# A change to a kernel

A Trainium2 kernel in raw Bass. Each change is traced through the code before it is run; then its result is given, and at the end why.

## The inputs

The reference program's inputs, by name, type and shape:

~~~text
x: float32 [625, 256]
src: int32 [20000]
dst: int32 [20000]
L0_gnn_W_l: float32 [256, 256]
L0_gnn_W_r: float32 [256, 256]
L0_gnn_b_r: float32 [256]
L0_mix_Wqkv: float32 [768, 256]
L0_mix_bqkv: float32 [768]
L0_mix_Wproj: float32 [256, 256]
L0_mix_bproj: float32 [256]
L0_mix_temperature: float32 [1, 8, 1, 1]
L0_ffn_W1: float32 [256, 1024]
L0_ffn_b1: float32 [1024]
L0_ffn_Wg: float32 [1024, 8]
L0_ffn_bg: float32 [8]
L0_ffn_Wd: float32 [8, 1024, 256]
L0_ffn_bd: float32 [8, 256]
~~~

## The kernel

This version passes the check below. Parts that the changes do not touch are left out, as marked.

~~~python
from contextlib import ExitStack
import concourse.bass as bass
from concourse import mybir
F32 = mybir.dt.float32
F16 = mybir.dt.float16
BF16 = mybir.dt.bfloat16
I32 = mybir.dt.int32
U32 = mybir.dt.uint32
ALU = mybir.AluOpType
ACT = mybir.ActivationFunctionType
AX = mybir.AxisListType
P = 128
LN_EPS = 1e-5
NORM_EPS = 1e-12
def gps_layer(nc, x, src, dst, w_qkv, b_qkv, w_lr, b_r, w_proj, b_proj, temp,
              w1, b1, wg, bg, wd, bd, rows_sorted, out):
    N, C = x.shape
    TP = 125
    T = N // TP
    KC = C // P
    NCH = src.shape[1]
    GC = 10
    NG = NCH // GC
    OHW = TP * (T - 1) + P
    H = temp.shape[1]
    D = C // H
    HG = P // D
    SC2 = float(D) ** 0.5
    SC = SC2 ** 0.5
    HID = w1.shape[2]
    KH = HID // P
    E = bg.shape[1]
    HALF = [(0, (N + 1) // 2), ((N + 1) // 2, N)]
    HW = HALF[0][1]
    BANK = 512
    SPLIT = [(0, BANK), (BANK, N)]
    assert N == T * TP and NG * GC == NCH and NG % 2 == 0 and H == 2 * HG
    with ExitStack() as ctx:
        def sb(name, shape, dt=F32):
            return ctx.enter_context(nc.sbuf_tensor(name, shape, dt))
        def sem(name):
            return ctx.enter_context(nc.semaphore(name))
        ps = ctx.enter_context(nc.psum_tensor("ps", [P, 8, BANK], F32))
        psf = ps[:, :, :].rearrange("p b n -> p (b n)")
        x_sb = sb("x_sb", [TP, T, C])
        src_i = sb("src_i", [TP, NCH], I32)
        dst_i = sb("dst_i", [TP, NCH], I32)
        wqkv_sb = sb("wqkv_sb", [P, KC, 3 * C])
        bqkv_sb = sb("bqkv_sb", [1, 3 * C])
        wlr_sb = sb("wlr_sb", [P, KC, 2 * C])
        wproj_sb = sb("wproj_sb", [P, KC, C])
        br_sb = sb("br_sb", [TP, C])
        bproj_sb = sb("bproj_sb", [TP, C])
        temp_sb = sb("temp_sb", [TP, H])
        w1_sb = sb("w1_sb", [P, KC, HID])
# ... lines 56 to 58 left out
        WD = E * KH * C
        OH = 2 * 2 * GC * OHW // 2
        BIG = 2 * KH * N
        LATE = -(-(OH - BIG) // (KH * C))
# ... lines 63 to 66 left out
        ident = sb("ident", [P, P])
        blk = sb("blk", [P, P])
        identh = sb("identh", [P, P], F16)
        node_ids = sb("node_ids", [TP, OHW], F16)
        ids_m1 = sb("ids_m1", [TP, OHW], F16)
        ones_c = sb("ones_c", [P, P])
# ... lines 73 to 77 left out
        src_f = sb("src_f", [TP, NCH])
        dst_f = sb("dst_f", [TP, NCH])
# ... lines 80 to 84 left out
        at_sb = sb("at_sb", [P, T * N])
        qk_sb = sb("qk_sb", [P, 2560])
        oh = mem[0:TP, WD + BIG - OH:WD + BIG].bitcast(BF16).rearrange("p (b w j n) -> p b w j n", b=2, w=2, j=GC)
# ... lines 88 to 93 left out
        RW = rows_sorted.shape[1]
        row = sb("row", [TP, T, RW])
        x2 = row[:, :, 0:C]
        x2n = row[:, :, C:2 * C]
        selp = row[:, :, 2 * C:2 * C + E]
        node = row[:, :, 2 * C + E]
        bn = sb("bn", [TP, T, 6])
        mv = sb("mv", [TP, T, 2])
        rstd = sb("rstd", [TP, T])
        xn = x2n
        xnT = sb("xnT", [P, KC, N])
        xb = sb("xb", [TP, T, C])
        qk = qk_sb[0:TP, :].rearrange("p (t c) -> p t c", t=T)
        sq = at_sb[0:TP, 0:T * 2 * C].rearrange("p (t c) -> p t c", t=T)
# ... lines 108 to 111 left out
        MA = sb("MA", [P, 2, P])
        ks = sb("ks", [P, 2])
        vs = sb("vs", [P, 2])
        NGB = 4
        g = qk_sb[0:TP, 0:NGB * 2 * HW].rearrange("p (b i n) -> p b i n", b=NGB, i=2)
        yT = sb("yT", [P, 2, N])
        uq = yT
        AT = at_sb[0:TP, :].rearrange("p (s n) -> p s n", s=T)
        cnt = sb("cnt", [TP, T])
        x2nT = xnT
        lg = sb("lg", [TP, T, E])
        mx = sb("mx", [TP, T])
        ex = sb("ex", [TP, T, E])
        se = sb("se", [TP, T])
# ... lines 126 to 131 left out
        pos_f = sb("pos_f", [TP, T])
# ... lines 133 to 141 left out
        in_bqkv = sem("in_bqkv")
# ... lines 143 to 149 left out
        pool_const = sem("pool_const")
# ... lines 151 to 153 left out
        flag_sum = sem("flag_sum")
        flags_ready = sem("flags_ready")
        oh_ready = sem("oh_ready")
        steps_ready = sem("steps_ready")
        half_ready = sem("half_ready")
        st_ps = sem("st_ps")
        A_left = sem("A_left")
        st_copied_a = sem("st_copied_a")
        st_copied_v = sem("st_copied_v")
        hl_ready = sem("hl_ready")
        oh_free = sem("oh_free")
        var_ready = sem("var_ready")
        std_ready = sem("std_ready")
        xn_ready = sem("xn_ready")
        xT_ps = sem("xT_ps")
        xT_ready = sem("xT_ready")
        qkv_ps = sem("qkv_ps")
        qkv_copied = sem("qkv_copied")
# ... lines 172 to 189 left out
        rp_ps = sem("rp_ps")
        x2_ready = sem("x2_ready")
# ... lines 192 to 200 left out
        rows_back = sem("rows_back")
        esum_ps = sem("esum_ps")
        eflags_ready = sem("eflags_ready")
        selT_ps = sem("selT_ps")
# ... lines 205 to 209 left out
        AW = TP + 1
        def a_block(s, t):
            return ps[:, s, AW * t:AW * (t + 1)] if t < 4 else ps[:, 5 + s // 4, AW * (s % 4):AW * (s % 4 + 1)]
        def count_parts():
            for s in range(T):
                yield tiles(AT[:, s, 0:4 * TP]), ps[0:TP, s, 0:4 * AW].rearrange("p (t n) -> p t n", n=AW)
            yield AT[:, 0:4, 4 * TP:N], ps[0:TP, 5, 0:4 * AW].rearrange("p (t n) -> p t n", n=AW)
            yield AT[:, 4, 4 * TP:N], ps[0:TP, 6, 0:AW]
        ACT_STEPS = (5, 6)
        def wide(b):
            return psf[:, BANK * b:BANK * b + T * P].rearrange("p (t n) -> p t n", n=P)[:, :, 0:TP]
        def wide_h(b):
            return ps[:, b, :].bitcast(F16)[:, 0:T * P].rearrange("p (t n) -> p t n", n=P)[:, :, 0:TP]
        ST_BANKS = (6, 7, 4, 5)
        def tiles(row):
            return row.rearrange("p (t n) -> p t n", n=TP)
        units = [(hg, hf, m, pr) for hg in range(2) for hf in range(2) for m in range(T) for pr in range(2)]
        SLOTS = 3
        block = ctx.enter_context(nc.Block())
        @block.sync
        def _(sp):
            sp.dma_start(src_i[:, :], src).then_inc(in_e, 16)
            sp.dma_start(dst_i[:, :], dst).then_inc(in_e, 16)
            sp.dma_start(wqkv_sb[:, :, :], w_qkv).then_inc(in_wqkv, 16)
            sp.dma_start(bqkv_sb[:, :], b_qkv).then_inc(in_bqkv, 16)
            sp.dma_start(wlr_sb[:, :, :], w_lr).then_inc(in_wlr, 16)
            sp.dma_start(br_sb[:, :], b_r.partition_broadcast(TP)).then_inc(in_bias, 16)
            sp.dma_start(bproj_sb[:, :], b_proj.partition_broadcast(TP)).then_inc(in_bias, 16)
            sp.dma_start(temp_sb[:, :], temp.partition_broadcast(TP)).then_inc(in_bias, 16)
            sp.dma_start(wproj_sb[:, :, :], w_proj).then_inc(in_wproj, 16)
            sp.dma_start(w1_sb[:, :, :], w1).then_inc(in_w1, 16)
            sp.dma_start(b1_sb[:, :], b1).then_inc(in_gate, 16)
            sp.dma_start(wg_sb[:, :, :], wg).then_inc(in_gate, 16)
            sp.dma_start(bg_sb[:, :], bg.partition_broadcast(TP)).then_inc(in_gate, 16)
            sp.dma_start(bd_sb[:, :], bd).then_inc(in_bd, 16)
            for e in range(E):
                if e == E - LATE:
                    sp.wait_ge(A_done, 1)
                sp.dma_start(wd_sb[:, e, :, :], wd[:, e, :, :]).then_inc(in_wd, 16)
            sp.wait_ge(rows_sent, 16 * T)
            sp.dma_start(row[:, :, :], rows_sorted.rearrange("(t p) c -> p t c", p=TP)).then_inc(rows_back, 16)
        @block.gpsimd
        def _(pool):
            made = [0]
            def step(ins):
                made[0] += 1
                ins.then_inc(pool_chain, 1)
                pool.wait_ge(pool_chain, made[0])
# ... lines 258 to 269 left out
            step(nc.gpsimd.tensor_copy(identh[:, :], ident[:, :]))
            nc.gpsimd.memset(zeros[:, :], 0.0).then_inc(pool_const, 1)
            step(nc.gpsimd.iota(erank[:, :], pattern=[[-1, E]], base=E, channel_multiplier=0,
                                allow_small_or_imprecise_dtypes=True))
# ... lines 274 to 280 left out
            step(nc.gpsimd.affine_select(out=tri[:, :], in_=tri[:, :], compare_op=ALU.is_gt, fill=0.0,
                                         base=0, pattern=[[1, TP]], channel_multiplier=-1))
            nc.gpsimd.memset(z[:, :, C:C + 1], 1.0).then_inc(pool_const, 1)
            pool.wait_ge(in_x, 16)
            pool.wait_ge(in_bias, 48)
# ... lines 286 to 289 left out
            nc.gpsimd.iota(node, pattern=[[TP, T]], base=0, channel_multiplier=1,
                           allow_small_or_imprecise_dtypes=True).then_inc(pool_const, 1)
            for t in range(T):
                pool.wait_ge(scales_ready, 1)
# ... lines 294 to 301 left out
                ins.then_inc(hl_ready, 1)
            pool.wait_ge(pool_const, 3)
            pool.wait_ge(pos_ready, 1)
            for t in range(T):
                nc.gpsimd.indirect_dma_start(rows_sorted, bass.IndirectOffsetOnAxis(pos[:, t:t + 1], 0),
                                             row[:, t, :], None).then_inc(rows_sent, 16)
            for t in range(T):
                pool.wait_ge(acc_ready, T * E + t + 1)
                nc.gpsimd.indirect_dma_start(out, bass.IndirectOffsetOnAxis(node_u[:, t:t + 1], 0),
                                             x2[:, t, :], None).then_inc(out_sent, 16)
            pool.wait_ge(out_sent, 16 * T)
        @block.scalar
        def _(act):
            act.dma_start(x_sb[:, :, :], x.rearrange("(t p) c -> p t c", p=TP)).then_inc(in_x, 16)
            act.wait_ge(var_ready, 1)
            nc.scalar.activation(rstd[:, :], rstd[:, :], ACT.Sqrt).then_inc(std_ready, 1)
            for c in range(KC):
                act.wait_ge(xT_ps, c + 1)
                nc.scalar.copy(tiles(xnT[:, c, :]), wide(2 * c)).then_inc(xT_ready, 1)
            for t in range(T):
                act.wait_ge(qkv_ps, t + 1)
                nc.scalar.copy(qk[:, t, :], ps[0:TP, 6 + t % 2, :])
                nc.scalar.activation(sq[:, t, :], ps[0:TP, 6 + t % 2, :], ACT.Square)
                nc.scalar.copy(v[:, t, :], ps[0:TP, 4 + t % 2, 0:C])
                if t == 0:
                    act.wait_ge(pool_const, 2)
                nc.scalar.copy(z[:, t, 0:C], ps[0:TP, 4 + t % 2, C:2 * C]).then_inc(qkv_copied, 1)
            act.wait_ge(half_ready, 1)
            def steps(first, last):
                with act.Fori(first, last) as i:
                    for b in range(2):
                        act.wait_ge(oh_free, 2 * i + b + 1)
                        for j in range(ACT_STEPS[b]):
                            col = i * (2 * GC) + (b * GC + j)
                            ins = nc.scalar.activation(oh[:, b, 1, j, :], ids_m1[:, :], ACT.Sign,
                                                       bias=half_dst[:, bass.ds(col, 1)])
                        ins.then_inc(steps_ready, 1)
            steps(0, 1)
            act.wait_ge(norm_sq, 1)
            nc.scalar.activation(nrm[:, 0, :, :], nrm[:, 0, :, :], ACT.Sqrt, scale=SC2)
            nc.scalar.activation(nrm[:, 1, :, :], nrm[:, 1, :, :], ACT.Sqrt).then_inc(norm_sd, 1)
            steps(1, NG // 2)
            act.wait_ge(A_done, 1)
            for counts, sums in count_parts():
                nc.scalar.copy(counts, sums[..., 0:TP]).then_inc(A_left, 1)
            for c in range(2):
                act.wait_ge(qkT_ps, c + 1)
                nc.scalar.copy(tiles(qT[:, c, :]), wide(2 * c)).then_inc(qkT_copied, 1)
            for n in range(0, 2 * H, 2):
                act.wait_ge(st_ps, n + 1)
                nc.scalar.copy(tiles(st[:, n % 2, n // 2, :]), wide_h(ST_BANKS[n % 4])).then_inc(st_copied_a, 1)
            for u, (hg, hf, m, pr) in enumerate(units):
                lo, hi = HALF[hf]
                w = hi - lo
                act.wait_ge(s_ps, u + 1)
                if u >= NGB:
                    act.wait_ge(g_used, (u - NGB) // 2 + 1)
                b = 2 * (u % SLOTS)
                nc.scalar.activation(g[:, u % NGB, :, 0:w], ps[0:TP, b:b + 2, 0:w], ACT.Square,
                                     bias=sc2_col[0:TP, :]).then_inc(g_ready, 1)
            act.wait_ge(var_ready, 2)
            nc.scalar.activation(rstd[:, :], rstd[:, :], ACT.Sqrt).then_inc(std_ready, 1)
            for c in range(KC):
                act.wait_ge(xT_ps, KC + c + 1)
                nc.scalar.copy(tiles(x2nT[:, c, :]), wide(2 * c)).then_inc(xT_ready, 1)
            act.wait_ge(in_gate, 48)
            def hidden(again):
                for k in range(KH):
                    act.wait_ge(f_ps, again * KH + k + 1)
                    nc.scalar.activation(hT[:, k, :], psf[:, 1024 * (k % 2):1024 * (k % 2) + N], ACT.Gelu,
                                         bias=b1_sb[:, k:k + 1]).then_inc(h_ready, 1)
            hidden(0)
            act.wait_ge(ex_in, 1)
            nc.scalar.activation(ex[:, :, :], lg[:, :, :], ACT.Exp).then_inc(ex_ready, 1)
            for c in range(KC):
                act.wait_ge(xT_ps, 2 * KC + c + 1)
                nc.scalar.copy(tiles(x2nT[:, c, :]), wide(2 * c)).then_inc(xT_ready, 1)
            hidden(1)
        @block.vector
        def _(dve):
            made = [0]
            def step(ins):
                made[0] += 1
                ins.then_inc(dve_chain, 1)
                dve.wait_ge(dve_chain, made[0])
# ... lines 387 to 389 left out
            step(nc.vector.tensor_copy(dst_f[:, :], dst_i[:, :]))
            nc.vector.tensor_scalar(half_dst[:, :], dst_f[:, :], -1.0, 0.5, ALU.mult, ALU.add).then_inc(half_ready, 1)
            dve.wait_ge(pool_chain, 3)
            step(nc.vector.tensor_tensor(ge, dst_f[:, None, :].broadcast_to([TP, T + 1, NCH]),
                                         thr[:, :, None].broadcast_to([TP, T + 1, NCH]), ALU.is_ge))
            step(nc.vector.tensor_tensor(inr, ge[:, 0:T, :], ge[:, 1:T + 1, :], ALU.subtract))
            nc.vector.tensor_reduce(in_tile[:, :, :], inr.rearrange("p k (g j) -> p k g j", j=GC),
                                    AX.X, ALU.add).then_inc(flag_rows, 1)
            dve.wait_ge(in_x, 16)
            for t in range(T):
                step(nc.vector.bn_stats(bn[:, t, :], x_sb[:, t, :]))
                step(nc.vector.bn_aggr(mv[:, t, :], bn[:, t, :]))
            nc.vector.tensor_scalar(rstd[:, :], mv[:, :, 1], LN_EPS, None, ALU.add).then_inc(var_ready, 1)
            dve.wait_ge(flag_sum, 1)
            dve.wait_ge(pool_chain, 3 + T)
# ... lines 405 to 410 left out
            nc.vector.tensor_copy(flags[:, :], flag_g[:, :]).then_inc(flags_ready, 1)
            dve.wait_ge(std_ready, 1)
            step(nc.vector.reciprocal(rstd[:, :], rstd[:, :]))
            for t in range(T):
                ins = nc.vector.tensor_scalar(xn[:, t, :], x_sb[:, t, :], mv[:, t, 0:1], rstd[:, t:t + 1],
                                              ALU.subtract, ALU.mult)
            ins.then_inc(xn_ready, 1)
            def fill(first, last):
                with dve.Fori(first, last) as i:
                    for b in range(2):
                        dve.wait_ge(oh_free, 2 * i + b + 1)
                        for j in range(GC):
                            col = i * (2 * GC) + (b * GC + j)
                            ins = nc.vector.tensor_scalar(oh[:, b, 0, j, :], node_ids[:, :],
                                                          src_f[:, bass.ds(col, 1)], None, ALU.is_equal)
                            if j >= ACT_STEPS[b]:
                                ins = nc.vector.tensor_scalar(oh[:, b, 1, j, :], ids_m1[:, :],
                                                              dst_f[:, bass.ds(col, 1)], 2.0, ALU.is_ge, ALU.mult)
                        ins.then_inc(oh_ready, 1)
            fill(0, 1)
            dve.wait_ge(qkv_copied, T)
            for w in range(2):
                ins = nc.vector.tensor_reduce(
                    nrm[:, w, :, :], sq[:, :, w * C:(w + 1) * C].rearrange("p t (h d) -> p t h d", d=D),
                    AX.X, ALU.add)
            ins.then_inc(norm_sq, 1)
            fill(1, 2)
# ... lines 438 to 441 left out
            nc.vector.scalar_tensor_tensor(nrm[:, 0, :, :], nrm[:, 0, :, :], SC2,
                                           temp_sb[:, None, :].broadcast_to([TP, T, H]), ALU.mult, ALU.mult)
            nc.vector.tensor_scalar(nrm[:, 1, :, :], nrm[:, 1, :, :], SC, None, ALU.mult).then_inc(scales_ready, 1)
            fill(2, NG // 2)
            for n, (counts, sums) in enumerate(count_parts()):
                dve.wait_ge(A_left, n + 1)
                nc.vector.tensor_tensor(counts, sums[..., 1:AW], counts, ALU.subtract).then_inc(A_copied, 1)
            dve.wait_ge(m_ps, 1)
            for hg in range(2):
# ... lines 451 to 455 left out
            for n in range(1, 2 * H, 2):
                dve.wait_ge(st_ps, n + 1)
                nc.vector.tensor_copy(tiles(st[:, n % 2, n // 2, :]), wide_h(ST_BANKS[n % 4])).then_inc(st_copied_v, 1)
            for hg in range(2):
                dve.wait_ge(u_ps, hg + 1)
# ... lines 461 to 463 left out
            for hg in range(2):
                dve.wait_ge(n_ps, hg + 1)
                nc.vector.tensor_scalar(rn[:, hg, :], psf[:, 1024 * hg:1024 * hg + N],
                                        2.0 * N * SC2 * SC2, None, ALU.add).then_inc(n_ready, 1)
            dve.wait_ge(n_ready, 2)
            for hg in range(2):
                step(nc.vector.reciprocal(rn[:, hg, :], rn[:, hg, :]))
            for k in range(4):
                hg, (lo, hi) = k // 2, HALF[k % 2]
                dve.wait_ge(g_used, T * (k + 1))
                nc.vector.scalar_tensor_tensor(yT[:, hg, lo:hi], ps[:, 6 + k % 2, 0:hi - lo], vs[:, hg:hg + 1],
                                               rn[:, hg, lo:hi], ALU.add, ALU.mult).then_inc(y_ready, 1)
            dve.wait_ge(xb_ready, 1)
            for t in range(T):
                dve.wait_ge(rp_ps, t + 1)
                a = ps[0:TP, 2 * (t % 2), :]
                r = ps[0:TP, 2 * (t % 2) + 1, :]
                step(nc.vector.tensor_scalar(cnt[:, t:t + 1], a[:, C:C + 1], 2.0, None, ALU.max))
                step(nc.vector.reciprocal(cnt[:, t:t + 1], cnt[:, t:t + 1]))
                step(nc.vector.scalar_tensor_tensor(x2[:, t, :], a[:, 0:C], cnt[:, t:t + 1], xb[:, t, :],
                                                    ALU.mult, ALU.add))
                nc.vector.tensor_tensor(x2[:, t, :], x2[:, t, :], r[:, 0:C], ALU.add).then_inc(x2_ready, 1)
                dve.wait_ge(x2_ready, t + 1)
                step(nc.vector.bn_stats(bn[:, t, :], x2[:, t, :]))
                step(nc.vector.bn_aggr(mv[:, t, :], bn[:, t, :]))
            nc.vector.tensor_scalar(rstd[:, :], mv[:, :, 1], LN_EPS, None, ALU.add).then_inc(var_ready, 1)
            dve.wait_ge(std_ready, 2)
            step(nc.vector.reciprocal(rstd[:, :], rstd[:, :]))
            for t in range(T):
                ins = nc.vector.tensor_scalar(x2n[:, t, :], x2[:, t, :], mv[:, t, 0:1], rstd[:, t:t + 1],
                                              ALU.subtract, ALU.mult)
            ins.then_inc(xn_ready, 1)
            dve.wait_ge(lg_ps, 1)
            dve.wait_ge(in_gate, 48)
            step(nc.vector.tensor_tensor(lg[:, :, :], ps[0:TP, 4, 0:T * E].rearrange("p (t e) -> p t e", e=E),
                                         bg_sb[:, None, :].broadcast_to([TP, T, E]), ALU.add))
            step(nc.vector.tensor_reduce(mx[:, :], lg[:, :, :], AX.X, ALU.max))
            mxb = mx[:, :, None].broadcast_to([TP, T, E])
            nc.vector.tensor_tensor(lg[:, :, :], lg[:, :, :], mxb, ALU.subtract).then_inc(ex_in, 1)
            dve.wait_ge(ex_in, 1)
            step(nc.vector.scalar_tensor_tensor(eq[:, :, :], lg[:, :, :], 0.0,
# ... lines 505 to 507 left out
            nc.vector.tensor_tensor(eq[:, :, :], eq[:, :, :], rk[:, :, None].broadcast_to([TP, T, E]),
                                    ALU.is_equal).then_inc(rank_in, 1)
            dve.wait_ge(rank_in, 1)
            dve.wait_ge(ex_ready, 1)
# ... lines 512 to 519 left out
            step(nc.vector.tensor_tensor(at_e[:, :, :], inc[:, :, :], tot[:, :, :], ALU.subtract))
            step(nc.vector.tensor_tensor(at_e[:, :, :], at_e[:, :, :], pre, ALU.add))
            step(nc.vector.tensor_tensor(at_e[:, :, :], at_e[:, :, :], eq[:, :, :].rearrange("p t e -> p e t"),
                                         ALU.mult))
            step(nc.vector.tensor_reduce(pos_f[:, :], at_e[:, :, :].rearrange("p e t -> p t e"), AX.X, ALU.add))
            nc.vector.tensor_copy(pos[:, :], pos_f[:, :]).then_inc(pos_ready, 1)
            dve.wait_ge(rows_back, 16)
            nc.vector.tensor_copy(node_u[:, :], node)
            dve.wait_ge(esum_ps, 1)
            step(nc.vector.tensor_scalar(eflag_f[:, :, :], ps[0:1, 4, 64:64 + T * E].rearrange(
                "p (t e) -> p t e", e=E), 0.0, None, ALU.is_gt))
            step(nc.vector.tensor_tensor(eflag_f[:, :, :], eflag_f[:, :, :],
                                         bits[:, :, None].broadcast_to([1, T, E]), ALU.mult))
            step(nc.vector.tensor_reduce(eflag_g[:, :], eflag_f[:, :, :].rearrange("p t e -> p e t"),
                                         AX.X, ALU.add))
            nc.vector.tensor_copy(eflags[:, :], eflag_g[:, :]).then_inc(eflags_ready, 1)
            dve.wait_ge(selT_ps, 1)
            nc.vector.tensor_copy(tiles(selT[:, :]), wide(5)[0:E]).then_inc(selT_ready, 1)
            for t in range(T):
                dve.wait_ge(bd_ps, t + 1)
                nc.vector.tensor_tensor(x2[:, t, :], x2[:, t, :], ps[0:TP, t, 0:C], ALU.add
                                        ).then_inc(acc_ready, 1)
            with dve.Fori(0, E) as e:
                for t in range(T):
                    dve.wait_ge(e_ps, e * T + (t + 1))
                    dve.wait_ge(acc_ready, e * T + (t + 1))
                    nc.vector.scalar_tensor_tensor(x2[:, t, :], ps[0:TP, t, 0:C],
                                                   row[:, t, bass.ds(e + 2 * C, 1)], x2[:, t, :],
                                                   ALU.mult, ALU.add).then_inc(acc_ready, 1)
        @block.tensor
        def _(pe):
            mm = nc.tensor.matmul
            pe.sem_inc(oh_free, 2)
            pe.wait_ge(pool_const, 1)
            pe.wait_ge(flag_rows, 1)
            mm(ps[0:1, 6, 0:T * NG], ones_c[0:TP, 0:1], in_tile[:, :, :].rearrange("p k g -> p (k g)"),
               start=True, stop=True).then_inc(flag_sum, 1)
            pe.wait_ge(xn_ready, 1)
            for c in range(KC):
                for t in range(T):
                    ins = nc.tensor.transpose(wide(2 * c)[:, t, :], xn[:, t, P * c:P * (c + 1)], ident[0:TP, 0:TP])
                ins.then_inc(xT_ps, 1)
            pe.wait_ge(in_wqkv, 16)
            pe.wait_ge(in_bqkv, 16)
            pe.wait_ge(in_wlr, 16)
            pe.wait_ge(xT_ready, KC)
            for t in range(T):
                if t >= 2:
                    pe.wait_ge(qkv_copied, t - 1)
                own = slice(TP * t, TP * (t + 1))
                for c in range(KC):
                    mm(ps[0:TP, 6 + t % 2, :], xnT[:, c, own], wqkv_sb[:, c, 0:2 * C], start=(c == 0), stop=False)
                mm(ps[0:TP, 6 + t % 2, :], ones_c[0:1, 0:TP], bqkv_sb[:, 0:2 * C], start=False, stop=True)
                b = 4 + t % 2
                for c in range(KC):
                    mm(ps[0:TP, b, 0:C], xnT[:, c, own], wqkv_sb[:, c, 2 * C:3 * C], start=(c == 0), stop=False)
                mm(ps[0:TP, b, 0:C], ones_c[0:1, 0:TP], bqkv_sb[:, 2 * C:3 * C], start=False, stop=True)
                for c in range(KC):
                    ins = mm(ps[0:TP, b, C:2 * C], xnT[:, c, own], wlr_sb[:, c, 0:C], start=(c == 0),
                             stop=(c == KC - 1))
                ins.then_inc(qkv_ps, 1)
            pe.wait_ge(qkv_copied, T)
            pe.wait_ge(flags_ready, 1)
            for b in range(7):
                mm(ps[:, b, :], zeros[:, 0:P], zeros[:, :], start=True, stop=False, skip_group_check=True)
            with pe.Fori(0, NG // 2) as i:
                for b in range(2):
                    has = pe.value_load(flags[0:1, bass.ds(i * 2 + b, 1)])
                    pe.wait_ge(oh_ready, 2 * i + b + 1)
                    pe.wait_ge(steps_ready, 2 * i + b + 1)
                    for t in range(T):
# ... lines 591 to 596 left out
                    mm(ps[:, 6, 256:384], zeros[:, 0:P], zeros[:, 0:P], start=False, stop=False,
                       skip_group_check=True).then_inc(oh_free, 1)
            for b in range(7):
                ins = mm(ps[:, b, 0:2], zeros[:, 0:P], zeros[:, 0:2], start=False, stop=True, skip_group_check=True)
            ins.then_inc(A_done, 1)
            pe.wait_ge(hl_ready, T)
            for c in range(2):
# ... lines 604 to 606 left out
                ins.then_inc(qkT_ps, 1)
            pe.wait_ge(pool_const, 2)
            pe.wait_ge(A_copied, T + 2)
            for hg in range(2):
# ... lines 611 to 647 left out
            def scores(u):
                hg, hf, m, pr = units[u]
                lo, hi = HALF[hf]
                if u >= SLOTS:
                    pe.wait_ge(g_ready, u - SLOTS + 1)
                for i in range(2):
                    h = HG * hg + 2 * pr + i
                    ins = mm(ps[0:TP, 2 * (u % SLOTS) + i, 0:hi - lo], st[:, 1, h, TP * m:TP * (m + 1)],
                             st[:, 0, h, lo:hi], start=True, stop=True)
                ins.then_inc(s_ps, 1)
# ... lines 658 to 683 left out
            for t in range(T):
                if t >= 2:
                    pe.wait_ge(x2_ready, t - 1)
                own = slice(TP * t, TP * (t + 1))
                b = 2 * (t % 2)
                for s in range(T):
                    mm(ps[0:TP, b, 0:C + 1], AT[:, s, own], z[:, s, :], start=(s == 0), stop=(s == T - 1))
                for c in range(KC):
                    mm(ps[0:TP, b + 1, 0:C], xnT[:, c, own], wlr_sb[:, c, C:2 * C], start=(c == 0), stop=False)
                for c in range(KC):
                    ins = mm(ps[0:TP, b + 1, 0:C], yT[:, c, own], wproj_sb[:, c, :], start=False,
                             stop=(c == KC - 1))
                ins.then_inc(rp_ps, 1)
            def hidden(again):
                for c in range(KC):
                    for t in range(T):
                        ins = nc.tensor.transpose(wide(2 * c)[:, t, :], x2n[:, t, P * c:P * (c + 1)],
                                                  ident[0:TP, 0:TP])
                    ins.then_inc(xT_ps, 1)
                if again:
                    selp2 = row[:, :, 2 * C:2 * C + E]
                    for t in range(T):
                        ins = mm(ps[0:1, 4, 64 + E * t:64 + E * (t + 1)], ones_c[0:TP, 0:1], selp2[:, t, :],
                                 start=True, stop=True)
                    ins.then_inc(esum_ps, 1)
                    for t in range(T):
                        ins = nc.tensor.transpose(wide(5)[0:E, t, :], selp2[:, t, :], ident[0:TP, 0:TP])
                    ins.then_inc(selT_ps, 1)
                pe.wait_ge(xT_ready, (2 + again) * KC)
                for k in range(KH):
                    if k >= 2:
                        pe.wait_ge(h_ready, again * KH + k - 1)
                    for lo, hi in SPLIT:
                        for c in range(KC):
                            ins = mm(psf[:, 1024 * (k % 2) + lo:1024 * (k % 2) + hi],
                                     w1_sb[:, c, P * k:P * (k + 1)], x2nT[:, c, lo:hi],
                                     start=(c == 0), stop=(c == KC - 1))
                    ins.then_inc(f_ps, 1)
            pe.wait_ge(xn_ready, 2)
            pe.wait_ge(in_w1, 16)
            hidden(0)
            pe.wait_ge(in_gate, 48)
            pe.wait_ge(h_ready, KH)
            for t in range(T):
                for k in range(KH):
                    ins = mm(ps[0:TP, 4, E * t:E * (t + 1)], hT[:, k, TP * t:TP * (t + 1)], wg_sb[:, k, :],
                             start=(k == 0), stop=(k == KH - 1))
            ins.then_inc(lg_ps, 1)
            pe.wait_ge(rank_in, 1)
            sel = eq[:, :, :].rearrange("p t e -> p (t e)")
            mm(ps[0:TP, 5, 0:T * E], tri[:, :], sel, start=True, stop=True)
            mm(ps[0:TP, 6, 0:T * E], ones_c[0:TP, 0:TP], sel, start=True, stop=True).then_inc(rank_ps, 1)
            pe.wait_ge(rows_back, 16)
            hidden(1)
            pe.wait_ge(h_ready, 2 * KH)
            pe.wait_ge(selT_ready, 1)
            pe.wait_ge(in_bd, 16)
            for t in range(T):
                mm(ps[0:TP, t, 0:C], selT[:, TP * t:TP * (t + 1)], bd_sb[:, :],
                   start=True, stop=True).then_inc(bd_ps, 1)
            pe.wait_ge(in_wd, 16 * E)
            pe.wait_ge(eflags_ready, 1)
            with pe.Fori(0, E) as e:
                has = pe.value_load(eflags[0:1, bass.ds(e, 1)])
                for t in range(T):
# ... lines 749 to 754 left out
                    with pe.Else():
                        mm(ps[0:TP, t, 0:C], zeros[:, 0:TP], zeros[:, 0:C], start=True, stop=True).then_inc(e_ps, 1)
_OUT = (625, 256)
def kernel(**inputs):
# ... lines 759 to 761 left out
    a = {k: np.asarray(v) for k, v in inputs.items()}
    def rows(w, k):
        return np.ascontiguousarray(w.reshape(k, 128, -1).transpose(1, 0, 2))
    tp = 125
# ... lines 766 to 784 left out
    args = [nc.dram_tensor(f"in_{n}", v.shape, mybir.dt.from_np(v.dtype), kind="ExternalInput").ap()
            for n, v in arrays.items()]
    out = nc.dram_tensor("out_0", _OUT, F32, kind="ExternalOutput").ap()
    rows_sorted = nc.dram_tensor("rows_sorted", (625, 521), F32, kind="Internal").ap()
# ... lines 789 to 792 left out
~~~

## The check

Each version is built for the chip and then run in the instruction-level simulator with its race detector on. The run must end, and the outputs must be finite and agree with the reference within bounds. A version can fail by a data race, a semaphore race, a deadlock, NaN or inf, wrong values, a read of memory that it has not written, or a refusal by the build. The simulator fills memory that was never written with NaN and refuses most reads of bytes that still belong to an earlier tile.

## Change 1, to the kernel above

~~~diff
--- before.py
+++ after.py
@@ -46,7 +46,7 @@
         src_i = sb("src_i", [TP, NCH], I32)
         dst_i = sb("dst_i", [TP, NCH], I32)
         wqkv_sb = sb("wqkv_sb", [P, KC, 3 * C])
-        bqkv_sb = sb("bqkv_sb", [1, 3 * C])
+        bqkv_sb = sb("bqkv_sb", [TP, 3 * C])
         wlr_sb = sb("wlr_sb", [P, KC, 2 * C])
         wproj_sb = sb("wproj_sb", [P, KC, C])
         br_sb = sb("br_sb", [TP, C])
@@ -116,6 +116,9 @@
         g = qk_sb[0:TP, 0:NGB * 2 * HW].rearrange("p (b i n) -> p b i n", b=NGB, i=2)
         yT = sb("yT", [P, 2, N])
         uq = yT
+        PW = N + N % 2
+        perm = at_sb[0:TP, 0:T * PW // 2].bitcast(BF16).rearrange("p (t n) -> p t n", t=T)
+        xs = qk_sb[0:TP, 0:3 * T * C // 2].bitcast(BF16).rearrange("p (i t c) -> p i t c", i=3, t=T)
         AT = at_sb[0:TP, :].rearrange("p (s n) -> p s n", s=T)
         cnt = sb("cnt", [TP, T])
         x2nT = xnT
@@ -157,6 +160,15 @@
         steps_ready = sem("steps_ready")
         half_ready = sem("half_ready")
         st_ps = sem("st_ps")
+        z_copied = sem("z_copied")
+        sq_ready = sem("sq_ready")
+        var2_ready = sem("var2_ready")
+        std2_ready = sem("std2_ready")
+        xn2_ready = sem("xn2_ready")
+        x2T_ps = sem("x2T_ps")
+        x2T_ready = sem("x2T_ready")
+        xs_ready = sem("xs_ready")
+        perm_ready = sem("perm_ready")
         A_left = sem("A_left")
         st_copied_a = sem("st_copied_a")
         st_copied_v = sem("st_copied_v")
@@ -220,6 +232,8 @@
             return psf[:, BANK * b:BANK * b + T * P].rearrange("p (t n) -> p t n", n=P)[:, :, 0:TP]
         def wide_h(b):
             return ps[:, b, :].bitcast(F16)[:, 0:T * P].rearrange("p (t n) -> p t n", n=P)[:, :, 0:TP]
+        def x2T_bank(t):
+            return ps[:, 4 + t % 4, 0:KC * TP].rearrange("p (c n) -> p c n", c=KC)
         ST_BANKS = (6, 7, 4, 5)
         def tiles(row):
             return row.rearrange("p (t n) -> p t n", n=TP)
@@ -231,7 +245,7 @@
             sp.dma_start(src_i[:, :], src).then_inc(in_e, 16)
             sp.dma_start(dst_i[:, :], dst).then_inc(in_e, 16)
             sp.dma_start(wqkv_sb[:, :, :], w_qkv).then_inc(in_wqkv, 16)
-            sp.dma_start(bqkv_sb[:, :], b_qkv).then_inc(in_bqkv, 16)
+            sp.dma_start(bqkv_sb[:, :], b_qkv.partition_broadcast(TP)).then_inc(in_bqkv, 16)
             sp.dma_start(wlr_sb[:, :, :], w_lr).then_inc(in_wlr, 16)
             sp.dma_start(br_sb[:, :], b_r.partition_broadcast(TP)).then_inc(in_bias, 16)
             sp.dma_start(bproj_sb[:, :], b_proj.partition_broadcast(TP)).then_inc(in_bias, 16)
@@ -318,14 +332,12 @@
             for c in range(KC):
                 act.wait_ge(xT_ps, c + 1)
                 nc.scalar.copy(tiles(xnT[:, c, :]), wide(2 * c)).then_inc(xT_ready, 1)
+            act.wait_ge(pool_const, 2)
             for t in range(T):
                 act.wait_ge(qkv_ps, t + 1)
-                nc.scalar.copy(qk[:, t, :], ps[0:TP, 6 + t % 2, :])
-                nc.scalar.activation(sq[:, t, :], ps[0:TP, 6 + t % 2, :], ACT.Square)
-                nc.scalar.copy(v[:, t, :], ps[0:TP, 4 + t % 2, 0:C])
-                if t == 0:
-                    act.wait_ge(pool_const, 2)
-                nc.scalar.copy(z[:, t, 0:C], ps[0:TP, 4 + t % 2, C:2 * C]).then_inc(qkv_copied, 1)
+                nc.scalar.copy(z[:, t, 0:C], ps[0:TP, 4 + t % 2, C:2 * C]).then_inc(z_copied, 1)
+                act.wait_ge(qkv_copied, t + 1)
+                nc.scalar.activation(sq[:, t, :], qk[:, t, :], ACT.Square).then_inc(sq_ready, 1)
             act.wait_ge(half_ready, 1)
             def steps(first, last):
                 with act.Fori(first, last) as i:
@@ -359,11 +371,12 @@
                 b = 2 * (u % SLOTS)
                 nc.scalar.activation(g[:, u % NGB, :, 0:w], ps[0:TP, b:b + 2, 0:w], ACT.Square,
                                      bias=sc2_col[0:TP, :]).then_inc(g_ready, 1)
-            act.wait_ge(var_ready, 2)
-            nc.scalar.activation(rstd[:, :], rstd[:, :], ACT.Sqrt).then_inc(std_ready, 1)
-            for c in range(KC):
-                act.wait_ge(xT_ps, KC + c + 1)
-                nc.scalar.copy(tiles(x2nT[:, c, :]), wide(2 * c)).then_inc(xT_ready, 1)
+            for t in range(T):
+                act.wait_ge(var2_ready, t + 1)
+                nc.scalar.activation(rstd[:, t:t + 1], rstd[:, t:t + 1], ACT.Sqrt).then_inc(std2_ready, 1)
+            for t in range(T):
+                act.wait_ge(x2T_ps, t + 1)
+                nc.scalar.copy(x2nT[:, :, TP * t:TP * (t + 1)], x2T_bank(t)).then_inc(x2T_ready, 1)
             act.wait_ge(in_gate, 48)
             def hidden(again):
                 for k in range(KH):
@@ -374,8 +387,8 @@
             act.wait_ge(ex_in, 1)
             nc.scalar.activation(ex[:, :, :], lg[:, :, :], ACT.Exp).then_inc(ex_ready, 1)
             for c in range(KC):
-                act.wait_ge(xT_ps, 2 * KC + c + 1)
-                nc.scalar.copy(tiles(x2nT[:, c, :]), wide(2 * c)).then_inc(xT_ready, 1)
+                act.wait_ge(xT_ps, KC + c + 1)
+                nc.scalar.copy(x2nT[:, c, :], psf[:, 1024 * c:1024 * c + N]).then_inc(xT_ready, 1)
             hidden(1)
         @block.vector
         def _(dve):
@@ -415,20 +428,31 @@
                 ins = nc.vector.tensor_scalar(xn[:, t, :], x_sb[:, t, :], mv[:, t, 0:1], rstd[:, t:t + 1],
                                               ALU.subtract, ALU.mult)
             ins.then_inc(xn_ready, 1)
+            def fill_chunk(b, j, col):
+                ins = nc.vector.tensor_scalar(oh[:, b, 0, j, :], node_ids[:, :], src_f[:, bass.ds(col, 1)], None,
+                                              ALU.is_equal)
+                if j >= ACT_STEPS[b]:
+                    ins = nc.vector.tensor_scalar(oh[:, b, 1, j, :], ids_m1[:, :], dst_f[:, bass.ds(col, 1)], 2.0,
+                                                  ALU.is_ge, ALU.mult)
+                if j == GC - 1:
+                    ins.then_inc(oh_ready, 1)
             def fill(first, last):
                 with dve.Fori(first, last) as i:
                     for b in range(2):
                         dve.wait_ge(oh_free, 2 * i + b + 1)
                         for j in range(GC):
-                            col = i * (2 * GC) + (b * GC + j)
-                            ins = nc.vector.tensor_scalar(oh[:, b, 0, j, :], node_ids[:, :],
-                                                          src_f[:, bass.ds(col, 1)], None, ALU.is_equal)
-                            if j >= ACT_STEPS[b]:
-                                ins = nc.vector.tensor_scalar(oh[:, b, 1, j, :], ids_m1[:, :],
-                                                              dst_f[:, bass.ds(col, 1)], 2.0, ALU.is_ge, ALU.mult)
-                        ins.then_inc(oh_ready, 1)
-            fill(0, 1)
-            dve.wait_ge(qkv_copied, T)
+                            fill_chunk(b, j, i * (2 * GC) + (b * GC + j))
+            dve.wait_ge(in_bqkv, 16)
+            dve.wait_ge(oh_free, 2)
+            for t in range(T):
+                dve.wait_ge(qkv_ps, t + 1)
+                nc.vector.tensor_tensor(qk[:, t, :], ps[0:TP, 6 + t % 2, :], bqkv_sb[:, 0:2 * C], ALU.add)
+                dve.wait_ge(z_copied, t + 1)
+                nc.vector.tensor_tensor(v[:, t, :], ps[0:TP, 4 + t % 2, 0:C], bqkv_sb[:, 2 * C:3 * C], ALU.add
+                                        ).then_inc(qkv_copied, 1)
+                for n in range(2 * GC * t // T, 2 * GC * (t + 1) // T):
+                    fill_chunk(n // GC, n % GC, n)
+            dve.wait_ge(sq_ready, T)
             for w in range(2):
                 ins = nc.vector.tensor_reduce(
                     nrm[:, w, :, :], sq[:, :, w * C:(w + 1) * C].rearrange("p t (h d) -> p t h d", d=D),
@@ -474,25 +498,32 @@
                 nc.vector.scalar_tensor_tensor(yT[:, hg, lo:hi], ps[:, 6 + k % 2, 0:hi - lo], vs[:, hg:hg + 1],
                                                rn[:, hg, lo:hi], ALU.add, ALU.mult).then_inc(y_ready, 1)
             dve.wait_ge(xb_ready, 1)
-            for t in range(T):
-                dve.wait_ge(rp_ps, t + 1)
-                a = ps[0:TP, 2 * (t % 2), :]
-                r = ps[0:TP, 2 * (t % 2) + 1, :]
-                step(nc.vector.tensor_scalar(cnt[:, t:t + 1], a[:, C:C + 1], 2.0, None, ALU.max))
-                step(nc.vector.reciprocal(cnt[:, t:t + 1], cnt[:, t:t + 1]))
-                step(nc.vector.scalar_tensor_tensor(x2[:, t, :], a[:, 0:C], cnt[:, t:t + 1], xb[:, t, :],
-                                                    ALU.mult, ALU.add))
-                nc.vector.tensor_tensor(x2[:, t, :], x2[:, t, :], r[:, 0:C], ALU.add).then_inc(x2_ready, 1)
-                dve.wait_ge(x2_ready, t + 1)
-                step(nc.vector.bn_stats(bn[:, t, :], x2[:, t, :]))
-                step(nc.vector.bn_aggr(mv[:, t, :], bn[:, t, :]))
-            nc.vector.tensor_scalar(rstd[:, :], mv[:, :, 1], LN_EPS, None, ALU.add).then_inc(var_ready, 1)
-            dve.wait_ge(std_ready, 2)
-            step(nc.vector.reciprocal(rstd[:, :], rstd[:, :]))
-            for t in range(T):
-                ins = nc.vector.tensor_scalar(x2n[:, t, :], x2[:, t, :], mv[:, t, 0:1], rstd[:, t:t + 1],
-                                              ALU.subtract, ALU.mult)
-            ins.then_inc(xn_ready, 1)
+            for t in range(T + 1):
+                if t < T:
+                    dve.wait_ge(rp_ps, t + 1)
+                    a = ps[0:TP, 2 * (t % 2), :]
+                    rest = ps[0:TP, 2 * (t % 2) + 1, :]
+                    step(nc.vector.tensor_scalar(cnt[:, t:t + 1], a[:, C:C + 1], 2.0, None, ALU.max))
+                    step(nc.vector.reciprocal(cnt[:, t:t + 1], cnt[:, t:t + 1]))
+                    step(nc.vector.scalar_tensor_tensor(x2[:, t, :], a[:, 0:C], cnt[:, t:t + 1], xb[:, t, :],
+                                                        ALU.mult, ALU.add))
+                    nc.vector.tensor_tensor(x2[:, t, :], x2[:, t, :], rest[:, 0:C], ALU.add).then_inc(x2_ready, 1)
+                    dve.wait_ge(x2_ready, t + 1)
+                    step(nc.vector.bn_stats(bn[:, t, :], x2[:, t, :]))
+                    step(nc.vector.bn_aggr(mv[:, t, :], bn[:, t, :]))
+                    nc.vector.tensor_scalar(rstd[:, t:t + 1], mv[:, t, 1:2], LN_EPS, None, ALU.add
+                                            ).then_inc(var2_ready, 1)
+                if t >= 1:
+                    dve.wait_ge(std2_ready, t)
+                    step(nc.vector.reciprocal(rstd[:, t - 1:t], rstd[:, t - 1:t]))
+                    nc.vector.tensor_scalar(x2n[:, t - 1, :], x2[:, t - 1, :], mv[:, t - 1, 0:1], rstd[:, t - 1:t],
+                                            ALU.subtract, ALU.mult).then_inc(xn2_ready, 1)
+            dve.wait_ge(xn2_ready, T)
+            step(nc.vector.tensor_copy(xs[:, 0], x2n))
+            step(nc.vector.tensor_tensor(v[:, :, :], x2n, xs[:, 0], ALU.subtract))
+            step(nc.vector.tensor_copy(xs[:, 1], v[:, :, :]))
+            step(nc.vector.tensor_tensor(v[:, :, :], v[:, :, :], xs[:, 1], ALU.subtract))
+            nc.vector.tensor_copy(xs[:, 2], v[:, :, :]).then_inc(xs_ready, 1)
             dve.wait_ge(lg_ps, 1)
             dve.wait_ge(in_gate, 48)
             step(nc.vector.tensor_tensor(lg[:, :, :], ps[0:TP, 4, 0:T * E].rearrange("p (t e) -> p t e", e=E),
@@ -523,6 +554,9 @@
                                          ALU.mult))
             step(nc.vector.tensor_reduce(pos_f[:, :], at_e[:, :, :].rearrange("p e t -> p t e"), AX.X, ALU.add))
             nc.vector.tensor_copy(pos[:, :], pos_f[:, :]).then_inc(pos_ready, 1)
+            for t in range(T):
+                nc.vector.tensor_scalar(perm[:, t, :], node_ids[:, 0:PW], pos_f[:, t:t + 1], None, ALU.is_equal
+                                        ).then_inc(perm_ready, 1)
             dve.wait_ge(rows_back, 16)
             nc.vector.tensor_copy(node_u[:, :], node)
             dve.wait_ge(esum_ps, 1)
@@ -560,25 +594,21 @@
                     ins = nc.tensor.transpose(wide(2 * c)[:, t, :], xn[:, t, P * c:P * (c + 1)], ident[0:TP, 0:TP])
                 ins.then_inc(xT_ps, 1)
             pe.wait_ge(in_wqkv, 16)
-            pe.wait_ge(in_bqkv, 16)
             pe.wait_ge(in_wlr, 16)
             pe.wait_ge(xT_ready, KC)
             for t in range(T):
                 if t >= 2:
                     pe.wait_ge(qkv_copied, t - 1)
+                    pe.wait_ge(z_copied, t - 1)
                 own = slice(TP * t, TP * (t + 1))
-                for c in range(KC):
-                    mm(ps[0:TP, 6 + t % 2, :], xnT[:, c, own], wqkv_sb[:, c, 0:2 * C], start=(c == 0), stop=False)
-                mm(ps[0:TP, 6 + t % 2, :], ones_c[0:1, 0:TP], bqkv_sb[:, 0:2 * C], start=False, stop=True)
-                b = 4 + t % 2
-                for c in range(KC):
-                    mm(ps[0:TP, b, 0:C], xnT[:, c, own], wqkv_sb[:, c, 2 * C:3 * C], start=(c == 0), stop=False)
-                mm(ps[0:TP, b, 0:C], ones_c[0:1, 0:TP], bqkv_sb[:, 2 * C:3 * C], start=False, stop=True)
-                for c in range(KC):
-                    ins = mm(ps[0:TP, b, C:2 * C], xnT[:, c, own], wlr_sb[:, c, 0:C], start=(c == 0),
-                             stop=(c == KC - 1))
+                for lo, hi, b, w in ((0, 2 * C, 6 + t % 2, wqkv_sb[:, :, 0:2 * C]),
+                                     (0, C, 4 + t % 2, wqkv_sb[:, :, 2 * C:3 * C]),
+                                     (C, 2 * C, 4 + t % 2, wlr_sb[:, :, 0:C])):
+                    for c in range(KC):
+                        ins = mm(ps[0:TP, b, lo:hi], xnT[:, c, own], w[:, c, :], start=(c == 0), stop=(c == KC - 1))
                 ins.then_inc(qkv_ps, 1)
             pe.wait_ge(qkv_copied, T)
+            pe.wait_ge(z_copied, T)
             pe.wait_ge(flags_ready, 1)
             for b in range(7):
                 mm(ps[:, b, :], zeros[:, 0:P], zeros[:, :], start=True, stop=False, skip_group_check=True)
@@ -694,33 +724,34 @@
                     ins = mm(ps[0:TP, b + 1, 0:C], yT[:, c, own], wproj_sb[:, c, :], start=False,
                              stop=(c == KC - 1))
                 ins.then_inc(rp_ps, 1)
+            for t in range(T):
+                pe.wait_ge(xn2_ready, t + 1)
+                if t >= 4:
+                    pe.wait_ge(x2T_ready, t - 3)
+                for c in range(KC):
+                    ins = nc.tensor.transpose(x2T_bank(t)[:, c], x2n[:, t, P * c:P * (c + 1)], ident[0:TP, 0:TP])
+                ins.then_inc(x2T_ps, 1)
             def hidden(again):
-                for c in range(KC):
-                    for t in range(T):
-                        ins = nc.tensor.transpose(wide(2 * c)[:, t, :], x2n[:, t, P * c:P * (c + 1)],
-                                                  ident[0:TP, 0:TP])
-                    ins.then_inc(xT_ps, 1)
-                if again:
-                    selp2 = row[:, :, 2 * C:2 * C + E]
-                    for t in range(T):
-                        ins = mm(ps[0:1, 4, 64 + E * t:64 + E * (t + 1)], ones_c[0:TP, 0:1], selp2[:, t, :],
-                                 start=True, stop=True)
-                    ins.then_inc(esum_ps, 1)
-                    for t in range(T):
-                        ins = nc.tensor.transpose(wide(5)[0:E, t, :], selp2[:, t, :], ident[0:TP, 0:TP])
-                    ins.then_inc(selT_ps, 1)
-                pe.wait_ge(xT_ready, (2 + again) * KC)
                 for k in range(KH):
                     if k >= 2:
                         pe.wait_ge(h_ready, again * KH + k - 1)
+                    if again and k == KH // 2:
+                        pe.wait_ge(rows_back, 16)
+                        for t in range(T):
+                            ins = mm(ps[0:1, 4, 64 + E * t:64 + E * (t + 1)], ones_c[0:TP, 0:1], selp[:, t, :],
+                                     start=True, stop=True)
+                        ins.then_inc(esum_ps, 1)
+                        for t in range(T):
+                            ins = nc.tensor.transpose(wide(5)[0:E, t, :], selp[:, t, :], ident[0:TP, 0:TP])
+                        ins.then_inc(selT_ps, 1)
                     for lo, hi in SPLIT:
                         for c in range(KC):
                             ins = mm(psf[:, 1024 * (k % 2) + lo:1024 * (k % 2) + hi],
                                      w1_sb[:, c, P * k:P * (k + 1)], x2nT[:, c, lo:hi],
                                      start=(c == 0), stop=(c == KC - 1))
                     ins.then_inc(f_ps, 1)
-            pe.wait_ge(xn_ready, 2)
             pe.wait_ge(in_w1, 16)
+            pe.wait_ge(x2T_ready, T)
             hidden(0)
             pe.wait_ge(in_gate, 48)
             pe.wait_ge(h_ready, KH)
@@ -733,7 +764,15 @@
             sel = eq[:, :, :].rearrange("p t e -> p (t e)")
             mm(ps[0:TP, 5, 0:T * E], tri[:, :], sel, start=True, stop=True)
             mm(ps[0:TP, 6, 0:T * E], ones_c[0:TP, 0:TP], sel, start=True, stop=True).then_inc(rank_ps, 1)
-            pe.wait_ge(rows_back, 16)
+            pe.wait_ge(xs_ready, 1)
+            pe.wait_ge(perm_ready, T)
+            for c in range(KC):
+                for lo, hi in SPLIT:
+                    for n in range(3 * T):
+                        ins = mm(psf[:, 1024 * c + lo:1024 * c + hi], xs[:, n // T, n % T, P * c:P * (c + 1)],
+                                 perm[:, n % T, lo:hi], start=(n == 0), stop=(n == 3 * T - 1))
+                ins.then_inc(xT_ps, 1)
+            pe.wait_ge(xT_ready, 2 * KC)
             hidden(1)
             pe.wait_ge(h_ready, 2 * KH)
             pe.wait_ge(selT_ready, 1)
~~~

### Trace

**1. Hunks in order.**
- `bqkv_sb` grows from 1 to `TP` partitions, and its DMA becomes a broadcast.
- New views: `perm` (bf16, over `at_sb`) and `xs` (bf16, over `qk_sb`). Nine new semaphores. `x2T_bank(t)` is bank `4 + t % 4`.
- Scalar: only `z` is copied from PSUM, and `sq` is squared from `qk`. The second Sqrt and the `x2nT` copy run per tile. The last copy reads `psf[:, 1024*c : +N]` after `xT_ps >= KC+c+1`.
- Vector: bias adds into `qk` and `v`, interleaved with `fill_chunk`. The second layer norm runs per tile. `x2n` is split three ways into `xs`, with `v` as scratch. `perm` is built from `pos_f`.
- Tensor: bias matmuls removed, `z_copied` waits added, per-tile transposes, `esum`/`selT` moved into the `k` loop of `hidden(1)`, permutation matmuls added.

**2. Numbers.** N=625, T=5, C=256, KC=2, PW=626. `RW`=521 gives E=8.
- `perm` takes 5·626/2 = 1565 of the 3125 fp32 columns of `at_sb`. Each row is 1252 bytes.
- `xs` takes 1920 of 2560 columns.
- OHW = 500+128 = 628, so `node_ids[:, 0:626]` is in range.
- `bqkv_sb` keeps 3072 bytes per partition.

**3. The qkv loop.**
- t=0: the PE fills banks 6 and 4 and sets `qkv_ps`=1. Scalar reads bank 4 and increments `z_copied`. Vector reads bank 6, waits `z_copied >= 1`, then reads bank 4. The two readers of bank 4 are therefore ordered.
- Scalar waits `qkv_copied >= 1` before squaring `qk[:,0]`. That increment sits on the `v` add, one Vector instruction behind the `qk` add, so the signal stands on a later instruction of the in-order Vector queue.
- t=2: the PE waits for both counters to reach 1 before reusing banks 6 and 4. t=4 waits for 3.
- In bank 4 the `v` group finishes before the `start` of the `z` group. A `start` clears bits and leaves the data.
- No wait cycle: `z_copied` needs only `qkv_ps` and `pool_const`.
- With 2·GC=20, tile t fills n=4t..4t+3. `oh_ready` fires at n=9 and n=19, two increments as in `fill(0, 1)`, after `oh_free >= 2`.
- `dve.wait_ge(sq_ready, T)` guards the `nrm` reduce.

**4. Second layer norm.**
- Vector increments `var2_ready` for tile t, then waits `std2_ready >= t` for tile t−1. Scalar needs only `var2_ready >= t+1`. At t=5 the wait is for 5, which Scalar supplies.
- Column `rstd[:, t]` passes Vector, Scalar, Vector by semaphore.
- The PE transposes come after all five `rp` groups. Their banks are 4, 5, 6, 7, 4, and t=4 waits `x2T_ready >= 1`. Each uses 250 columns of one bank.
- Banks 6 and 7 were read for `yT` on Vector ahead of `xn2_ready`.
- Does the copy into `x2nT` (alias of `xnT`) overtake the `rp` matmuls that read `xnT`? It waits on `x2T_ps`, attached to a later PE instruction. The Trainium skill, "TensorE: Matmul & The Clock Gate", states that matmuls finish in program order, which closes this.
- `hidden(0)` waits `x2T_ready >= 5`. Vector's last reads of banks 0–3 precede `xn2_ready`=5 and hence `x2T_ps`=5.

**5. Semaphore counts.** `xT_ps` reaches 2 after the first transposes and 3, 4 after the permutation groups. Scalar waits `KC+c+1` = 3, 4. `xT_ready` runs 2 then 4, matching `pe.wait_ge(xT_ready, 2 * KC)`. No wait on `xn_ready` 2, `var_ready` 2 or `std_ready` 2 remains in the printed lines.

**6. `xs` and `v`.**
- `xs` overlays `g`. The last Scalar write and PE read of `g` lie behind `dve.wait_ge(g_used, T * (k + 1))` at k=3.
- `dve.wait_ge(xn2_ready, T)` guards the read of `x2n`, and each link uses `step`.
- The definition of `v` and its PE readers are left out. The printed `rp_ps` waits stand after that PE section.
- The three bf16 terms carry about 24 bits, so the sum restores `x2n` closely.
- The later `rows_back` DMA overwrites `x2n`. It follows `rows_sent`, then `pos_ready`, which Vector issues after the `xs` chain.

**7. `perm` against its neighbours on Vector.** The printed sequence is:
- `step(tensor_reduce(pos_f…))`
- `tensor_copy(pos, pos_f).then_inc(pos_ready, 1)`
- the new `tensor_scalar(perm…, pos_f[:, t:t + 1])`

The `step` wait closes the read of `pos_f`. `perm` overwrites bytes of `AT` and `sq`, whose readers are the `rp` matmuls, complete by `rp_ps`=5. Whether `at_e`, `inc`, `tot` or `pre` alias `at_sb` is in left-out lines. The last read of `at_e` is stepped in any case. `node_ids` is fp16, exact for integers up to 2048.

**8. Permutation matmuls.**
- Outputs for c=0 are columns 0–511 (bank 0) and 512–624 (bank 1). For c=1 they are banks 2 and 3. No output crosses a bank.
- Both operands are bf16 with K=125, M=128. The result is `out[ch, pos] = Σ xs[p,t,ch]·(pos == pos_f[p,t])`, the same order as the `rows_sorted` scatter.
- Each group has 15 matmuls, with `start` on the first.
- Earlier readers of banks 0–3 are the `hidden(0)` Gelus, closed by `pe.wait_ge(h_ready, KH)`.
- Scalar overwrites `x2nT` after `xT_ps`, behind the `hidden(0)` matmuls. It reads banks 0–1 while the PE writes 2–3.
- `hidden(1)` starts after `xT_ready`=4.

**9. Moved `esum`/`selT` block.**
- `pe.wait_ge(rows_back, 16)` moved with it, so `selp` is the sorted data.
- Bank 4 was last read for `lg` on Vector, before `rank_in`.
- `wide(5)` spans 640 columns, banks 5 and 6. Vector's reads of the rank sums in those banks, partly in left-out lines, stand ahead of `pos_ready` and so `rows_back`.
- Vector then reads bank 4 while the PE writes banks 5–6, and reads 5–6 while `hidden(1)` writes 0–3. These are disjoint.
- Deadlock check: `rows_back` depends on Pool and Sync only after `pos_ready`.
- The `bd` matmul for t=4 writes bank 4 after `selT_ready`, which follows the stepped `esum` read.

**10. Waits removed with old blocks.**
- `pe.wait_ge(in_bqkv, 16)` is replaced by the Vector wait.
- `pe.wait_ge(qkv_copied, T)` before the zeroing of banks 0–6 still covers bank 6, and `z_copied` covers banks 4–5.
- `oh` writes by Vector now start after `qkv_ps >= 1`. They fall in `mem`, whose late `wd` experts wait on `A_done`.
- Pool's use of `qk` follows `scales_ready`, which follows `sq_ready`=5.
- Pool writes `xb` and `node`, which are untouched.

**11. Forecast.** No printed access lacks an order, the counts match, and all shapes fit. The riskiest new access is Scalar's Square of `qk[:, t, :]`. It is closed by `act.wait_ge(qkv_copied, t + 1)`, whose increment is one Vector instruction after the writer. The next risk is the aliasing of `v` and `perm` with left-out buffers. The version is expected to pass.

Verdict before the run: it passes the check (chance of passing: 77 in 100).

### Result

The version passed the check.

## Why change 1 passed

A near version failed with a data race:

~~~text
PsumBankConflict: PSUM bank conflict (core 0): Activation READ(ps) and the earlier DVE READ(ps) both use PSUM bank 4, partitions 0-31, and nothing orders them: the earlier instruction is DVE instruction #30 and engine Activation is only synchronized with DVE instructions through #28.
Prior Instruction I-624 : DVE TensorTensor out=[dt.float32@v_set:[[1280, 125], [1, 256]]] in=[dt.float32@ps_set+2048:[[4096, 125], [1, 256]], dt.float32@bqkv_sb_set+512:[[768, 125], [1, 256]]] op=AluOpType.add  update:S[qkv_copied]++1
[cut]
~~~

From that version to this one:

~~~diff
--- before.py
+++ after.py
@@ -234,5 +234,5 @@
             return ps[:, b, :].bitcast(F16)[:, 0:T * P].rearrange("p (t n) -> p t n", n=P)[:, :, 0:TP]
         def x2T_bank(t):
-            return psf[:, 4 * BANK:].rearrange("p (c n) -> p c n", c=KC)[:, :, P * t:P * t + TP]
+            return ps[:, 4 + t % 4, 0:KC * TP].rearrange("p (c n) -> p c n", c=KC)
         ST_BANKS = (6, 7, 4, 5)
         def tiles(row):
@@ -448,4 +448,5 @@
                 dve.wait_ge(qkv_ps, t + 1)
                 nc.vector.tensor_tensor(qk[:, t, :], ps[0:TP, 6 + t % 2, :], bqkv_sb[:, 0:2 * C], ALU.add)
+                dve.wait_ge(z_copied, t + 1)
                 nc.vector.tensor_tensor(v[:, t, :], ps[0:TP, 4 + t % 2, 0:C], bqkv_sb[:, 2 * C:3 * C], ALU.add
                                         ).then_inc(qkv_copied, 1)
@@ -726,4 +727,6 @@
             for t in range(T):
                 pe.wait_ge(xn2_ready, t + 1)
+                if t >= 4:
+                    pe.wait_ge(x2T_ready, t - 3)
                 for c in range(KC):
                     ins = nc.tensor.transpose(x2T_bank(t)[:, c], x2n[:, t, P * c:P * (c + 1)], ident[0:TP, 0:TP])
~~~

The most fragile place is the PSUM bank that holds both `v` and `z`. Before the change, Scalar alone read `ps[0:TP, 4 + t % 2, ...]`, so in that loop no second engine read that bank. Now Vector reads columns `0:C` for `v` and Scalar reads `C:2 * C` for `z`, and both are released by the same `qkv_ps` count.

The rule comes from the Trainium skill, "PSUM — Partial Sum Buffer": two engines on one bank and quadrant at once collide, even read against read on disjoint columns. The message applies the same rule.

`dve.wait_ge(z_copied, t + 1)` holds the `v` add until Scalar's copy has completed. In the other direction, Scalar's next read of that bank, for tile t+2, stands behind `act.wait_ge(qkv_copied, t + 1)`, which the `v` add increments.

The near version lacked the `z_copied` wait on Vector. I-624 is that `v` add: `ps_set+2048` is 4·512, the start of bank 4, and `bqkv_sb_set+512` is `2 * C`. It updates `qkv_copied`, and `v_set` carries no offset, so t=0. The Activation read is cut from the message. It is likely the `z` copy of tile 0. The pass is a simulator result; a chip run is not run.

The trace in hindsight. Step 3 decided it: both readers of bank 4 are ordered by `z_copied`. Step 11 ranked the Square of `qk` riskier.

False, step 3: "`z_copied` needs only `qkv_ps` and `pool_const`". For t≥1 the copy also stands behind `qkv_copied >= t`; there is still no cycle.

False, step 10: "`z_copied` covers banks 4–5". Their last reader is the `v` add, covered by `qkv_copied`=5.

False, step 7: the readers of `sq` are not the `rp` matmuls. They are Vector's own `nrm` reduces, which stand ahead of the `step` waits that precede `perm`, so the order still holds.

Steps 6, 7, 9 and 10 rested on left-out lines: the readers of `v`, aliases of `at_sb`, the rank read, and Pool's use of `qk` and `xb`. The pass settles these for the simulator. It does not settle, for the chip, the signal placed one Vector instruction after the `qk` writer.

To carry over. When a change splits the evacuation of one PSUM bank between Scalar and Vector, check that a semaphore orders the two reads in both directions, even when their columns are disjoint and both wait on the same matmul count.
